# A change to a kernel

A Trainium2 kernel in Tile for eight cores. Each change is traced through the code before it is run; then its result is given, and at the end why.

## The inputs

From the reference program:

~~~python
kernel_name = 'mk_adaln_d1_jaxref_r4_0c9ad8'
~~~

The reference program's inputs, by name, type and shape, before any split over the cores:

~~~text
L0_attn_X_embed: bfloat16 [2, 4096, 256]
L0_attn_Wq: bfloat16 [256, 256]
L0_attn_bq: bfloat16 [256]
L0_attn_Wk: bfloat16 [256, 256]
L0_attn_bk: bfloat16 [256]
L0_attn_Wv: bfloat16 [256, 256]
L0_attn_bv: bfloat16 [256]
L0_attn_Wo: bfloat16 [256, 256]
L0_attn_bo: bfloat16 [256]
L0_ffn_Wg: bfloat16 [256, 8]
L0_ffn_bg: bfloat16 [8]
L0_ffn_W1: bfloat16 [8, 256, 512]
L0_ffn_b1: bfloat16 [8, 512]
L0_ffn_W2: bfloat16 [8, 512, 256]
L0_ffn_b2: bfloat16 [8, 256]
L0_ffn_gamma: bfloat16 [256]
L0_ffn_beta: bfloat16 [256]
L0_c: bfloat16 [2, 256]
L0_wmod: bfloat16 [256, 1536]
~~~

## The kernel

This version passes the check below.

~~~python
import math
import concourse.bass as bass
import concourse.tile as tile
from concourse import mybir
from concourse.masks import make_identity
F32 = mybir.dt.float32
BF16 = mybir.dt.bfloat16
I16 = mybir.dt.int16
ALU = mybir.AluOpType
ACTF = mybir.ActivationFunctionType
AX = mybir.AxisListType
PSUM = bass.MemoryType.PSUM
P = 128
D = 256
NB = 4
BT = 256
NG = 16
NE = 8
FF = 512
SLOTS_PER_BLOCK, SIDE = 76, 44
SCALE = 1.0 / 256.0
SHIFT = 40.0
LOG2E = 1.4426950408889634
QMUL = SCALE * 128.0 * LOG2E
ESC = math.log(2.0) / 128.0
SLOTS = (3, 2)
EXP_A = 0.33188182
EXP_B = 0.66855135 / 0.33188182
YBIAS = 128.0 * (127.0 + math.log2(EXP_A))
LN_EPS = 1e-5
Z_LEAST, Z_MOST = 1e-25, 1e30
ORDERED = {mybir.EngineType.PE, mybir.EngineType.DVE, mybir.EngineType.Activation, mybir.EngineType.Pool}
GROUPS = [list(range(8))]
def input_shard_spec():
    return {
        "L0_attn_X_embed": ("core_a", ("core_b", "hbm"), None),
        "L0_c": ("core_a", None),
    }
def kernel(tc: tile.TileContext, ins: dict, outs: list) -> None:
    nc = tc.nc
    with (
        tc.tile_pool(name="const", bufs=1) as cp,
        tc.tile_pool(name="blk", bufs=2) as bp,
        tc.tile_pool(name="ework", bufs=4) as ep,
        tc.tile_pool(name="work", bufs=1) as wp,
        tc.tile_pool(name="small", bufs=4) as sp,
        tc.tile_pool(name="dram", bufs=2, space=bass.MemoryType.DRAM) as dp,
        tc.tile_pool(name="psS", bufs=1, space=PSUM) as psS,
        tc.tile_pool(name="psR", bufs=1, space=PSUM) as psR,
        tc.tile_pool(name="psM", bufs=2, space=PSUM) as psM,
        nc.allow_low_precision("bf16 operands"),
        nc.allow_non_contiguous_dma("small parameter loads"),
    ):
        _body(tc, nc, ins, outs, cp, bp, ep, wp, sp, dp, psS, psR, psM)
def _body(tc, nc, ins, outs, cp, bp, ep, wp, sp, dp, psS, psR, psM):
    X = ins["L0_attn_X_embed"]
    state = {"alone": True, "n": 0}
    def view(t, shape):
        v = t[0 : shape[0], 0 : math.prod(shape[1:])]
        return v if len(shape) == 2 else v.rearrange("p (a b) -> p a b", a=shape[1])
    def score_tile():
        n = SLOTS[state["n"] % 2]
        state["n"] += 1
        return psS.tile([P, n * 512], F32, name=f"sc{n}", tag=f"sc{n}"), n
    def unit():
        return psM.tile([P, 512], F32, name="unit", tag="unit")
    def mps(shape, dt=F32):
        t = unit()[:]
        return view(t if dt == F32 else t.bitcast(dt), shape)
    x_sb = cp.tile([P, 8, D], BF16, name="x_sb")
    xv = X.rearrange("a (t p) d -> p (a t) d", p=P)
    c_col = cp.tile([P, 2], BF16, name="c_col")
    nc.scalar.dma_start(out=c_col[:], in_=ins["L0_c"].rearrange("o (k p) -> p (o k)", p=P))
    nc.sync.dma_start(out=x_sb[:, 0:2], in_=xv[:, 0:2])
    wmod = cp.tile([P, 2, 6 * D], BF16, name="wmod")
    wmv = ins["L0_wmod"].rearrange("(k p) m -> p k m", p=P)
    nc.scalar.dma_start(out=wmod[:, :, 0 : 2 * D], in_=wmv[:, :, 0 : 2 * D])
    def load_w(name, m, eng):
        t = cp.tile([P, 2, m], BF16, name=name)
        eng.dma_start(out=t[:], in_=ins[name].rearrange("(k p) m -> p k m", p=P))
        return t
    def load_col(name, eng):
        t = cp.tile([P, 2], BF16, name=name + "_col")
        eng.dma_start(out=t[:], in_=ins[name].rearrange("(k p) -> p k", p=P))
        f = cp.tile([P, 2], F32, name=name + "_f")
        nc.scalar.copy(f[:], t[:])
        return f
    wk = load_w("L0_attn_Wk", D, nc.sync)
    wq = load_w("L0_attn_Wq", D, nc.sync)
    bk_f = load_col("L0_attn_bk", nc.sync)
    bq_f = load_col("L0_attn_bq", nc.scalar)
    bv_f = load_col("L0_attn_bv", nc.sync)
    wv = load_w("L0_attn_Wv", D, nc.scalar)
    nc.scalar.dma_start(out=wmod[:, :, 2 * D :], in_=wmv[:, :, 2 * D :])
    mhalf = cp.tile([P, 2], F32, name="mhalf")
    nc.gpsimd.memset(mhalf[:], -0.5)
    ident = cp.tile([P, P], BF16, name="ident")
    make_identity(nc, ident[:])
    ones_rf = cp.tile([1, P], F32, name="ones_rf")
    nc.vector.memset(ones_rf[:], 1.0)
    ones_cf = cp.tile([P, 1], F32, name="ones_cf")
    nc.vector.memset(ones_cf[:], 1.0)
    qTs = [cp.tile([P, 8, BT], BF16, name=f"qT{i}") for i in range(2)]
    kTs = [cp.tile([P, NG, BT], BF16, name=f"kT{i}") for i in range(2)]
    nc.vector.memset(kTs[0][:], 0.0)
    nc.vector.memset(qTs[0][:], 0.0)
    wz = [cp.tile([P, 48], BF16, name=f"wz{i}") for i in range(6)]
    identf = cp.tile([P, P], F32, name="identf")
    gsum = cp.tile([P, 8], BF16, name="gsum")
    def more_constants():
        nc.gpsimd.tensor_copy(identf[:], ident[:])
        nc.vector.tensor_reduce(gsum[:], ident[:].rearrange("p (g x) -> p g x", x=16), AX.X, ALU.add)
        for t in wz:
            nc.gpsimd.memset(t[:], 0.0)
    s_col = cp.tile([P, 2], BF16, name="s_col")
    th = sp.tile([P, 2], F32, name="th")
    nc.scalar.activation(th[:], c_col[:], ACTF.Tanh, scale=0.5)
    nc.vector.tensor_scalar(th[:], th[:], 1.0, 0.5, ALU.add, ALU.mult)
    nc.vector.tensor_tensor(s_col[:], th[:], c_col[:], ALU.mult)
    def mod_cols(p0, name):
        t = cp.tile([P, 2, 2], F32, name=name)
        mp = mps([P, 2, 2])
        for n in range(2):
            for m in range(2):
                for k in range(2):
                    o = (p0 + n) * D + m * P
                    nc.tensor.matmul(
                        mp[:, n, m : m + 1], lhsT=wmod[:, k, o : o + P], rhs=s_col[:, k : k + 1],
                        start=k == 0, stop=k == 1,
                    )
        nc.vector.tensor_copy(t[:, 0], mp[:, 0])
        nc.vector.tensor_scalar(t[:, 1], mp[:, 1], 1.0, None, ALU.add)
        return t[:, 0], t[:, 1]
    sa, ca = mod_cols(0, "mod_a")
    late = {}
    def prep():
        kT0 = kTs[0]
        w1 = cp.tile([P, NE, 2, FF], BF16, name="w1")
        w2 = cp.tile([P, NE, 4, D], BF16, name="w2")
        w1v = ins["L0_ffn_W1"].rearrange("e (k p) f -> p e k f", p=P)
        w2v = ins["L0_ffn_W2"].rearrange("e (k p) d -> p e k d", p=P)
        wo = load_w("L0_attn_Wo", D, nc.sync)
        def bcast_row(name, n):
            t = cp.tile([P, n], BF16, name=name + "_bc")
            nc.gpsimd.dma_start(out=t[:], in_=ins[name][:].partition_broadcast(P))
            return t
        bo_bc = bcast_row("L0_attn_bo", D)
        bg_bc = bcast_row("L0_ffn_bg", NE)
        gam_bc = bcast_row("L0_ffn_gamma", D)
        bet_bc = bcast_row("L0_ffn_beta", D)
        yield 0
        late["wg"] = load_w("L0_ffn_Wg", NE, nc.sync)
        b2 = cp.tile([NE, D], BF16, name="b2")
        nc.sync.dma_start(out=b2[:], in_=ins["L0_ffn_b2"][:])
        b1_ld = cp.tile([NE, FF], BF16, name="b1_ld")
        nc.sync.dma_start(out=b1_ld[:], in_=ins["L0_ffn_b1"][:])
        nc.sync.dma_start(out=x_sb[:, 2:8], in_=xv[:, 2:8])
        for e in range(0, NE, 2):
            nc.gpsimd.tensor_copy(w1[:, e, 0, 0:1], kT0[:, NG - 1, 0:1])
            nc.gpsimd.tensor_copy(w2[:, e, 0, 0:1], kT0[:, NG - 1, 0:1])
            nc.sync.dma_start(out=w1[:, e : e + 2], in_=w1v[:, e : e + 2])
            nc.sync.dma_start(out=w2[:, e : e + 2], in_=w2v[:, e : e + 2])
        nc.gpsimd.memset(kTs[1][:], 0.0)
        nc.gpsimd.memset(qTs[1][:], 0.0)
        yield 0
        late["sb"], late["cb"] = mod_cols(3, "mod_b")
        yield 0
        gab = cp.tile([P, 2, D], F32, name="gab")
        gp = mps([P, 2, D])
        for n, part in enumerate((2, 5)):
            for k in range(2):
                nc.tensor.matmul(
                    gp[:, n], lhsT=s_col[:, k : k + 1].to_broadcast([P, P]),
                    rhs=wmod[:, k, part * D : (part + 1) * D], start=k == 0, stop=k == 1,
                )
        nc.vector.tensor_copy(gab[:], gp)
        yield 0
        gmag = wp.tile([P, 2, D], F32, name="gmag", bufs=1)
        gsgn = wp.tile([P, 2, D], F32, name="gsgn", bufs=1)
        nc.vector.tensor_scalar(gsgn[:], gab[:], 0.0, 2.0, ALU.is_ge, ALU.mult)
        nc.vector.tensor_scalar(gsgn[:], gsgn[:], -1.0, None, ALU.add)
        nc.vector.scalar_tensor_tensor(gmag[:], gab[:], -1.0, gab[:], ALU.mult, ALU.max)
        nc.vector.scalar_tensor_tensor(gab[:], gmag[:], 0.25, gsgn[:], ALU.max, ALU.mult)
        wo_g = cp.tile([P, 2, D], BF16, name="wo_g")
        for k in range(2):
            nc.gpsimd.tensor_tensor(wo_g[:, k], wo[:, k], gab[:, 0], ALU.mult)
        gbo = cp.tile([P, D], F32, name="gbo")
        nc.gpsimd.tensor_tensor(gbo[:], bo_bc[:], gab[:, 0], ALU.mult)
        ggam = cp.tile([P, D], F32, name="ggam")
        nc.gpsimd.tensor_tensor(ggam[:], gam_bc[:], gab[:, 1], ALU.mult)
        gbet = cp.tile([P, D], F32, name="gbet")
        nc.gpsimd.tensor_tensor(gbet[:], bet_bc[:], gab[:, 1], ALU.mult)
        bg_f = cp.tile([P, NE], F32, name="bg_f")
        nc.gpsimd.tensor_copy(bg_f[:], bg_bc[:])
        b1c = cp.tile([P, 4, NE], F32, name="b1c")
        late.update(w1=w1, w2=w2, b2=b2, wo_g=wo_g, gbo=gbo, ggam=ggam, gbet=gbet, bg_f=bg_f, b1c=b1c)
        yield 0
        tp = mps([P, 4, NE], BF16)
        for ft in range(4):
            nc.tensor.transpose(tp[:, ft], b1_ld[:, ft * P : (ft + 1) * P], ident[0:NE, 0:NE])
        nc.vector.tensor_copy(b1c[:], tp)
        yield 0
    def ln_stats(srcs, n2):
        mv = sp.tile([P, 2, 2], F32, name="mv" + n2)
        for t in range(2):
            st = sp.tile([P, 6], F32, name="st" + n2)
            nc.vector.bn_stats(st[:], srcs[t])
            nc.vector.bn_aggr(mv[:, t], st[:])
        rs = sp.tile([P, 2], F32, name="rs" + n2)
        ve = sp.tile([P, 2], F32, name="ve" + n2)
        nc.vector.tensor_scalar(ve[:], mv[:, :, 1], LN_EPS, None, ALU.add)
        nc.gpsimd.tensor_tensor(rs[:], ve[:], mhalf[:], ALU.pow)
        return mv, rs
    def to_feature_major(dst, src, sc, sh):
        tp = mps([P, 4, P], BF16)
        for k in range(2):
            for t in range(2):
                nc.tensor.transpose(tp[:, 2 * k + t], src[:, t, k * P : (k + 1) * P], ident[:])
        yield 1
        for k in range(2):
            src_k = tp[:, 2 * k : 2 * k + 2].rearrange("p a b -> p (a b)")
            if state["alone"] and k:
                nc.scalar.activation(dst[:, k], src_k, ACTF.Identity, bias=sh[:, k : k + 1], scale=sc[:, k : k + 1])
            else:
                nc.vector.tensor_scalar(dst[:, k], src_k, sc[:, k : k + 1], sh[:, k : k + 1], ALU.mult, ALU.add)
        yield 2
    blocks = [dict() for _ in range(NB)]
    def proj(j):
        b = blocks[j]
        xs = [x_sb[:, 2 * j + t] for t in range(2)]
        mv, rs = ln_stats(xs, "1")
        if j == 0:
            more_constants()
        yield 2
        yield 2
        xh = wp.tile([P, 2, D], BF16, name="xh")
        for t in range(2):
            nc.vector.tensor_scalar(xh[:, t], xs[t], mv[:, t, 0:1], rs[:, t : t + 1], ALU.subtract, ALU.mult)
        yield 2
        hT = bp.tile([P, 2, BT], BF16, name="hT")
        yield from to_feature_major(hT, xh, ca, sa)
        def project(wt, evac):
            pp = mps([P, 2, BT])
            for m in range(2):
                for k in range(2):
                    nc.tensor.matmul(pp[:, m], lhsT=wt[:, k, m * P : (m + 1) * P], rhs=hT[:, k], start=k == 0, stop=k == 1)
            yield 1
            for m in range(2):
                evac(m, pp[:, m])
            yield 0
        kT, qT = kTs[j % 2], qTs[j % 2]
        kd = dp.tile([P, 2, BT], BF16, name="kd")
        qd = dp.tile([P, 2, BT], BF16, name="qd")
        kn = wp.tile([P, 2, BT], BF16, name="kn", bufs=1)
        qn = wp.tile([P, 2, BT], BF16, name="qn", bufs=1)
        ksq = wp.tile([P, 2, BT], BF16, name="ksq", bufs=1)
        qsq = wp.tile([P, 2, BT], BF16, name="qsq", bufs=1)
        def evac_k(m, ps):
            if state["alone"] and m:
                nc.scalar.activation(kn[:, m], ps, ACTF.Identity, bias=bk_f[:, m : m + 1], scale=1.0)
            else:
                nc.vector.tensor_scalar(kn[:, m], ps, bk_f[:, m : m + 1], None, ALU.add)
            nc.sync.dma_start(out=kd[:, m], in_=kn[:, m])
        def evac_q(m, ps):
            nc.vector.tensor_scalar(qn[:, m], ps, bq_f[:, m : m + 1], QMUL, ALU.add, ALU.mult)
            (nc.scalar if state["alone"] else nc.sync).dma_start(out=qd[:, m], in_=qn[:, m])
        yield from project(wk, evac_k)
        yield from project(wq, evac_q)
        kdv = kd[:].rearrange("(g x) m l -> x m g l", x=16)
        qdv = qd[:].rearrange("(g x) m l -> x m g l", x=16)
        for i in range(2):
            for m in range(2):
                nc.sync.dma_start(out=kT[64 * i : 64 * i + 16, m * 8 : m * 8 + 8], in_=kdv[:, m])
            (nc.scalar if state["alone"] else nc.sync).dma_start(out=qT[64 * i : 64 * i + 16], in_=qdv[:, i])
        def norms():
            nc.vector.tensor_tensor(qsq[:], qn[:], qn[:], ALU.mult)
            nc.vector.tensor_tensor(ksq[:], kn[:], kn[:], ALU.mult)
            yield 2
            npm = mps([P, 64])
            for w, sq in enumerate((qsq, ksq)):
                for t in range(2):
                    for m in range(2):
                        o = w * 32 + t * 16 + m * 8
                        nc.tensor.matmul(npm[:, o : o + 8], lhsT=sq[:, m, t * P : (t + 1) * P], rhs=gsum[:], start=True, stop=True)
            yield 1
            qmx = sp.tile([P, 1], F32, name="qmx")
            nc.vector.tensor_reduce(qmx[:], npm[:, 0:32], AX.X, ALU.max)
            nb = bp.tile([P, 2 * NG], F32, name="nb")
            nc.vector.tensor_scalar(nb[:], npm[:, 32:64], -0.5 * ESC * QMUL, SHIFT, ALU.mult, ALU.add)
            yield 2
            qt = mps([1, P])
            nc.tensor.transpose(qt, qmx[:], identf[:])
            yield 1
            q1 = sp.tile([1, 1], F32, name="q1")
            nc.vector.tensor_reduce(q1[:], qt, AX.X, ALU.max)
            yield 2
            qb = mps([P, 1])
            nc.tensor.matmul(qb, lhsT=ones_rf[:], rhs=q1[:], start=True, stop=True)
            yield 1
            qbs = sp.tile([P, 1], F32, name="qbs")
            nc.vector.tensor_scalar(qbs[:], qb, -0.5 * ESC / QMUL, None, ALU.mult)
            nc.vector.tensor_scalar(nb[:], nb[:], qbs[:], None, ALU.add)
            nbd = bp.tile([P, 2 * NG], F32, name="nbd")
            nc.vector.tensor_scalar(nbd[:], nb[:], 1.0 / ESC, YBIAS, ALU.mult, ALU.add)
            b["nb"], b["nbd"], b["kT"], b["qT"] = nb, nbd, kT, qT
            yield 0
        def evac_v(m, ps):
            nc.vector.tensor_scalar(vT[:, m], ps, bv_f[:, m : m + 1], None, ALU.add)
        vT = bp.tile([P, 2, BT], BF16, name="vT")
        b["vT"] = vT
        if state["alone"]:
            yield from norms()
            yield from project(wv, evac_v)
        else:
            yield from project(wv, evac_v)
            yield from norms()
    def rsum(R, w, E, n, first, last):
        par, cbk = divmod(n, 2)
        for q in range(4):
            g = cbk * 8 + q * 2 + par
            i, s, o = g // 8, (g % 8) // 2, g % 2
            col = (s * 2 + i) * 512 + o * 256
            lo = 16 - 16 * par
            nc.tensor.matmul(
                R[32 * q : 32 * q + 32, cbk], lhsT=w[:, lo : lo + 32], rhs=E[:, col : col + 256],
                start=first and par == 0, stop=last and par == 1,
                tile_position=(0, 32 * q), skip_group_check=True,
            )
    def score(b, dst, bt, p):
        kT, qT = b["kT"], b["qT"]
        half, g = divmod(bt, NG)
        s, i = divmod(p, 2)
        nc.tensor.matmul(
            dst, lhsT=kT[64 * i : 64 * i + 64, g, half * P : (half + 1) * P],
            rhs=qT[64 * i : 64 * i + 64, 2 * s : 2 * s + 2].rearrange("p a b -> p (a b)"),
            start=True, stop=True, tile_position=(64 * i, 0),
        )
    pend = []
    ready = []
    okall = cp.tile([P, NB], F32, name="okall")
    def check_z(j, zall):
        ok = sp.tile([P, 32], F32, name="ok")
        nc.vector.tensor_scalar(ok[:], zall[:], Z_LEAST, None, ALU.is_ge)
        nc.vector.scalar_tensor_tensor(ok[:], zall[:], Z_MOST, ok[:], ALU.is_le, ALU.mult)
        nc.vector.tensor_reduce(okall[:, j : j + 1], ok[:], AX.X, ALU.min)
    def share_ok():
        okm = cp.tile([P, 8], F32, name="okm")
        oke = cp.tile([P, 8, 8], F32, name="oke")
        nc.vector.tensor_reduce(okm[:, 0:1], okall[:], AX.X, ALU.min)
        nc.vector.tensor_copy(okm[:, 1:8], okm[:, 0:1].to_broadcast([P, 7]))
        with tc.collective(replica_groups=GROUPS, shared_outs=[oke[:]], sems=1) as cc:
            (recv,) = cc.sems
            inc = cc.remote_dma_broadcast_einops(oke[:], okm[:], remote_sem=recv, repeat="R p f -> S p R f")
            cc.wait_inc(recv, inc, acquire=[oke[:]])
        return oke
    def count_ok(oke):
        okp = sp.tile([P, 1], F32, name="okp")
        nc.vector.tensor_reduce(okp[:], oke[:].rearrange("p a b -> p (a b)"), AX.X, ALU.min)
        cps = mps([1, 1])
        nc.tensor.matmul(cps, lhsT=okp[:], rhs=ones_cf[:], start=True, stop=True)
        cnt = cp.tile([1, 1], mybir.dt.int32, name="cnt")
        nc.vector.tensor_copy(cnt[:], cps)
        return cnt
    def attn_true_max(j):
        b = blocks[j]
        R = psR.tile([P, 2, BT], F32, name="R")
        b["R"] = R
        for bt in range(32):
            E = ep.tile([P, 4096], BF16, name="E", bufs=7)
            zp = sp.tile([P, 8], F32, name="zp", bufs=10)
            mx = sp.tile([P, 4], F32, name="mx")
            z1 = sp.tile([P, 1], F32, name="z1")
            for again in range(2):
                for c in range(8):
                    du = unit()
                    score(b, du[:], bt, c)
                    if not again:
                        if c == 0:
                            nc.vector.tensor_reduce(z1[:], du[:], AX.X, ALU.max)
                        else:
                            nc.vector.tensor_reduce(mx[:, 0:1], du[:], AX.X, ALU.max)
                            nc.vector.tensor_tensor(z1[:], z1[:], mx[:, 0:1], ALU.max)
                    else:
                        nc.scalar.activation(
                            E[:, c * 512 : (c + 1) * 512], du[:], ACTF.Exp, bias=mx[:, 1:2], scale=ESC,
                            accum_out=zp[:, 0:1] if c == 0 else zp[:, 1:2],
                        )
                        if c:
                            nc.vector.tensor_tensor(zp[:, 0:1], zp[:, 0:1], zp[:, 1:2], ALU.add)
                if not again:
                    nc.vector.tensor_scalar(mx[:, 1:2], z1[:], -ESC, None, ALU.mult)
            nc.vector.reciprocal(wz[bt % 4][:, 16:32], zp[:, 0:1].to_broadcast([P, 16]))
            for n in range(4):
                rsum(R, wz[bt % 4], E, n, bt == 0, bt == 31)
    def attn(j, side):
        b = blocks[j]
        nb = b["nb"]
        R = psR.tile([P, 2, BT], F32, name="R")
        b["R"] = R
        zall = bp.tile([P, 32], F32, name="zall")
        b["zall"] = zall
        nbd = b["nbd"]
        st = {"live": [iter(g) for g in side], "held": None}
        def advance(g):
            r = next(g, None)
            if r is None:
                st["live"].remove(g)
            st["held"] = g if r == 1 else None
            return r
        def step():
            late_one = None
            if st["held"] is not None:
                g = st["held"]
                if advance(g) == 2:
                    late_one = g
            for g in st["live"]:
                if g is not late_one:
                    if advance(g) is not None:
                        return
        def flush():
            if st["held"] is not None:
                advance(st["held"])
        now = [0]
        powers = []
        squares = []
        zsums, zrecs = [], []
        due, nr, nw = [], [0], [0]
        steps = [0]
        def piece():
            rec, p = powers.pop(0)
            bt = rec["bt"]
            du = unit()
            score(b, du[:], bt, p)
            quarters(2)
            yi = ep.tile([P, 512], I16, name="yi", bufs=2)
            um = ep.tile([P, 512], I16, name="um", bufs=3)
            pw = ep.tile([P, 512], I16, name="pw", bufs=4)
            w2 = ep.tile([P, 512], F32, name="w2", bufs=4)
            nc.vector.tensor_scalar(yi[:], du[:], nbd[:, bt : bt + 1], 0.0, ALU.add, ALU.max)
            square()
            nc.vector.tensor_scalar(um[:], yi[:], 127, 0x3F80, ALU.bitwise_and, ALU.bitwise_or)
            uf = um[:].bitcast(BF16)
            nc.gpsimd.tensor_tensor(w2[:], uf, uf, ALU.mult)
            nc.vector.tensor_scalar(pw[:], yi[:], 0x7F80, None, ALU.bitwise_and)
            squares.append((now[0] + 2, rec, p, pw, w2))
        def square():
            if squares and squares[0][0] <= now[0]:
                _, rec, p, pw, w2 = squares.pop(0)
                nc.vector.scalar_tensor_tensor(
                    rec["E"][:, p * 512 : (p + 1) * 512], w2[:], EXP_B, pw[:].bitcast(BF16), ALU.add, ALU.mult,
                    accum_out=rec["zp"][:, p : p + 1],
                )
                if p == 7:
                    zsums.append((now[0] + 1, rec))
        def quarters(n):
            for _ in range(n):
                if not due or due[0][0] > now[0]:
                    return
                k = nr[0]
                rsum(R, *due[0][1:], k % 4, k < 4, k >= 124)
                nr[0] += 1
                if k % 4 == 3:
                    due.pop(0)
        def slot():
            now[0] += 1
            t = now[0]
            if zrecs and zrecs[0][0] <= t:
                _, rec = zrecs.pop(0)
                w = wz[nw[0] % 6]
                nw[0] += 1
                nc.vector.reciprocal(w[:, 16:32], zall[:, rec["bt"] : rec["bt"] + 1].to_broadcast([P, 16]))
                due.append((t + 2, w, rec["E"]))
            owed = steps[0] * SLOTS_PER_BLOCK < t * SIDE and st["live"]
            done = False
            if powers and (not owed or len(powers) > 3):
                flush()
                piece()
                done = True
            if owed or not done and st["live"]:
                steps[0] += 1
                step()
            quarters(2)
            square()
            if zsums and zsums[0][0] <= t:
                _, rec = zsums.pop(0)
                nc.vector.tensor_reduce(zall[:, rec["bt"] : rec["bt"] + 1], rec["zp"][:, rec["z"]], AX.X, ALU.add)
                zrecs.append((t + 1, rec))
        bal = [0.0, 0.0]
        for bt in range(32):
            E = ep.tile([P, 4096], BF16, name="E", bufs=7)
            zp = sp.tile([P, 8], F32, name="zp", bufs=10)
            nz = 2 if bal[1] <= bal[0] else 3
            total = sum(SLOTS[(state["n"] + c) % 2] for c in range(nz))
            rec = dict(bt=bt, E=E, zp=zp, z=slice(8 - (8 - total) - nz, 8))
            p0 = 0
            for c in range(nz):
                sc, n = score_tile()
                for u in range(n):
                    score(b, sc[:, u * 512 : (u + 1) * 512], bt, p0 + u)
                k = total - nz + c
                nc.scalar.activation(
                    E[:, p0 * 512 : (p0 + n) * 512], sc[:], ACTF.Exp,
                    bias=nb[:, bt : bt + 1], scale=ESC, accum_out=zp[:, k : k + 1],
                )
                p0 += n
                bal[0] += 427 * n + 236
                slot()
            powers += [(rec, p) for p in range(total, 8)]
            if total == 8:
                zsums.append((now[0] + 2, rec))
            bal[1] += 240 + 1720 * (8 - total) + 850 * SIDE / 32
        while powers or squares or zsums or zrecs:
            slot()
        now[0] += 9
        quarters(999)
        check_z(j, zall)
        print("left", j, now, steps, bal, len(st["live"]))
        while st["live"]:
            step()
    def post(j, alone):
        b = blocks[j]
        w1, w2, b1c = late["w1"], late["w2"], late["b1c"]
        oT = wp.tile([P, 2, BT], BF16, name="oT")
        nc.vector.tensor_tensor(oT[:], b["R"][:], b["vT"][:], ALU.mult)
        xb = wp.tile([P, 2, D], F32, name="xb", bufs=1)
        for t in range(2):
            nc.gpsimd.tensor_tensor(xb[:, t], x_sb[:, 2 * j + t], late["gbo"][:], ALU.add)
        yield 2
        x1 = wp.tile([P, 2, D], F32, name="x1", bufs=1)
        ap = mps([P, 2, D])
        for t in range(2):
            for k in range(2):
                nc.tensor.matmul(ap[:, t], lhsT=oT[:, k, t * P : (t + 1) * P], rhs=late["wo_g"][:, k], start=k == 0, stop=k == 1)
        yield 1
        nc.vector.tensor_tensor(x1[:], ap, xb[:], ALU.add)
        yield 0
        mv, rs = ln_stats([x1[:, 0], x1[:, 1]], "2")
        yield 2
        yield 2
        xh = wp.tile([P, 2, D], BF16, name="xh2")
        for t in range(2):
            nc.vector.tensor_scalar(xh[:, t], x1[:, t], mv[:, t, 0:1], rs[:, t : t + 1], ALU.subtract, ALU.mult)
        yield 2
        h2 = wp.tile([P, 2, BT], BF16, name="h2")
        yield from to_feature_major(h2, xh, late["cb"], late["sb"])
        xg = wp.tile([P, 2, D], F32, name="xg", bufs=1)
        for t in range(2):
            nc.gpsimd.tensor_tensor(xg[:, t], x1[:, t], late["gbet"][:], ALU.add)
        yield 0
        gates = wp.tile([P, 2, NE], F32, name="gates")
        gatb = wp.tile([P, 2, NE], BF16, name="gatb")
        lp = mps([P, 2, NE])
        for t in range(2):
            for k in range(2):
                nc.tensor.matmul(lp[:, t], lhsT=h2[:, k, t * P : (t + 1) * P], rhs=late["wg"][:, k], start=k == 0, stop=k == 1)
        yield 1
        lg = sp.tile([P, 2, NE], F32, name="lg")
        nc.vector.tensor_tensor(lg[:], lp, late["bg_f"][:].rearrange("p (a e) -> p a e", a=1).to_broadcast([P, 2, NE]), ALU.add)
        m8 = sp.tile([P, 2, 8], F32, name="m8")
        lm = sp.tile([P, 2, NE + 1], F32, name="lm")
        for t in range(2):
            nc.vector.max(m8[:, t], lg[:, t])
        for t in range(2):
            nc.vector.tensor_scalar(lm[:, t, 0:NE], lg[:, t], m8[:, t, 0:1], None, ALU.subtract)
        nc.vector.tensor_tensor(lm[:, :, NE], m8[:, :, 1], m8[:, :, 0], ALU.subtract)
        nc.vector.memset(m8[:, :, 2:8], 3e38)
        yield 2
        ex = sp.tile([P, 2, NE + 1], F32, name="ex")
        nc.scalar.activation(ex[:], lm[:], ACTF.Exp)
        rep = sp.tile([P, 2, NE], F32, name="rep")
        for t in range(2):
            nc.vector.match_replace(rep[:, t], m8[:, t], lg[:, t], 3e38)
        nc.vector.tensor_tensor(rep[:], rep[:], lg[:], ALU.not_equal)
        yield 2
        rd = sp.tile([P, 2], F32, name="rd")
        nc.vector.tensor_scalar(rd[:], ex[:, :, NE], 1.0, None, ALU.add)
        nc.vector.reciprocal(rd[:], rd[:])
        for t in range(2):
            nc.vector.scalar_tensor_tensor(gates[:, t], ex[:, t, 0:NE], rd[:, t : t + 1], rep[:, t], ALU.mult, ALU.mult)
        nc.vector.tensor_copy(gatb[:], gates[:])
        yield 2
        y = wp.tile([P, 2, D], F32, name="y", bufs=1)
        def y_start():
            gT = wp.tile([NE, 2, P], BF16, name="gT")
            tp = mps([NE, 2, P], BF16)
            for t in range(2):
                nc.tensor.transpose(tp[:, t], gatb[:, t], ident[:])
            yield 1
            nc.vector.tensor_copy(gT[:], tp)
            yield 2
            yp = mps([P, 2, D])
            for t in range(2):
                nc.tensor.matmul(yp[:, t], lhsT=gT[:, t], rhs=late["b2"][:], start=True, stop=False, skip_group_check=True)
                for k in range(2):
                    nc.tensor.matmul(
                        yp[:, t, k * P : (k + 1) * P], lhsT=h2[:, k, t * P : (t + 1) * P], rhs=ident[:],
                        start=False, stop=True, skip_group_check=True,
                    )
            yield 1
            nc.vector.tensor_copy(y[:], yp)
            yield 0
        if not alone:
            yield from y_start()
        def up(h1, hp, e, f0):
            for a in range(2):
                for k in range(2):
                    o = (f0 + a) * P
                    nc.tensor.matmul(hp[:, a], lhsT=w1[:, e, k, o : o + P], rhs=h2[:, k], start=k == 0, stop=k == 1)
            yield 1
            for a in range(2):
                ft = f0 + a
                if alone and a:
                    nc.scalar.activation(h1[:, ft], hp[:, a], ACTF.Relu, bias=b1c[:, ft, e : e + 1], scale=1.0)
                else:
                    nc.vector.tensor_scalar(h1[:, ft], hp[:, a], b1c[:, ft, e : e + 1], 0.0, ALU.add, ALU.max)
        def down(yp, h1, e):
            for t in range(2):
                for ft in range(4):
                    nc.tensor.matmul(yp[:, t], lhsT=h1[:, ft, t * P : (t + 1) * P], rhs=w2[:, e, ft], start=ft == 0, stop=ft == 3)
            yield 1
            for t in range(2):
                nc.vector.scalar_tensor_tensor(y[:, t], yp[:, t], gates[:, t, e : e + 1], y[:, t], ALU.mult, ALU.add)
        def part(sc, n):
            return sc[:, n * 512 : (n + 1) * 512].rearrange("p (a b) -> p a b", a=2)
        pend = None
        for e in range(NE):
            h1 = wp.tile([P, 4, BT], BF16, name="h1", bufs=3)
            if alone:
                sc, _ = score_tile()
                for n in range(2):
                    yield from up(h1, part(sc, n), e, 2 * n)
                if e == 0:
                    yield from y_start()
                if pend is not None:
                    yield from down(*pend)
                pend = (unit()[:].rearrange("p (a b) -> p a b", a=2), h1, e)
            else:
                for n in range(2):
                    yield from up(h1, mps([P, 2, BT]), e, 2 * n)
                    yield 0
                if pend is not None:
                    yield from down(mps([P, 2, D]), *pend)
                    yield 0
                pend = (h1, e)
        if alone:
            yield from down(*pend)
        else:
            yield from down(mps([P, 2, D]), *pend)
            yield 0
        mv, rs = ln_stats([y[:, 0], y[:, 1]], "3")
        yield 2
        yield 2
        o = wp.tile([P, 2, D], BF16, name="o")
        for t in range(2):
            nc.vector.tensor_scalar(y[:, t], y[:, t], mv[:, t, 0:1], rs[:, t : t + 1], ALU.subtract, ALU.mult)
            e = nc.vector if alone else nc.gpsimd
            e.tensor_tensor(y[:, t], y[:, t], late["ggam"][:], ALU.mult)
            e.tensor_tensor(o[:, t], y[:, t], xg[:, t], ALU.add)
        yield 0
        every = bp.tile([P, 8, 2 * D], BF16, name="every", bufs=1)
        with tc.collective(replica_groups=GROUPS, shared_outs=[every[:]], sems=1) as cc:
            (recv,) = cc.sems
            inc = cc.remote_dma_broadcast_einops(
                every[:], o[:].rearrange("p t d -> p (t d)"), remote_sem=recv, repeat="R p f -> S p R f"
            )
            cc.wait_inc(recv, inc, acquire=[every[:]])
        out = outs[0].rearrange("n l d -> (n l) d").rearrange("(r j t p) d -> j p r t d", r=8, j=NB, t=2)
        for t in range(2):
            nc.sync.dma_start(out=out[j][:, :, t], in_=every[:].rearrange("p r (t d) -> p r t d", t=2)[:, :, t])
        yield 0
    def chain(*gens):
        for g in gens:
            yield from g
    for _ in proj(0):
        pass
    state["alone"] = False
    for j in range(NB):
        gens = [proj(j + 1)] if j + 1 < NB else []
        if j == 0:
            gens = [chain(prep(), *gens)]
        else:
            gens.append(post(j - 1, False))
        with tc.manual_schedule(engines=ORDERED):
            attn(j, gens)
    state["alone"] = True
    oke = share_ok()
    for _ in post(NB - 1, True):
        pass
    count = nc.values_load(count_ok(oke)[0:1, 0:1], min_val=0, max_val=P)
    with tc.If(count < P):
        for j in range(NB):
            for _ in proj(j):
                pass
            attn_true_max(j)
            for _ in post(j, True):
                pass
~~~

## The check

Each version is built for the chip and then run in the instruction-level simulator with its race detector on. The run must end, and the outputs must be finite and agree with the reference within bounds. A version can fail by a data race, a semaphore race, a deadlock, NaN or inf, wrong values, a read of memory that it has not written, or a refusal by the build. The simulator fills memory that was never written with NaN and refuses most reads of bytes that still belong to an earlier tile. Tile gives a tile its slot at its first write; tiles of one tag take their slots in the order in which the code first writes them, while other ready work may be reordered; a deadlock over slots is found when the kernel is built. The race detector takes semaphore waits and drains, with what follows from them, as order. Queue order serves between TensorE's matmuls and transposes, except in the row-tile case below; on another engine it does not order a compute instruction's write after an earlier compute instruction's read, whatever the distance. It also counts as data races, when nothing orders them, two engines on one PSUM bank and 32-partition quadrant, reads included; two matmuls from different row tiles of one tiling mode into one bank and quadrant; and two Pool instructions in which different Q7 cores both read or both write the same 16 partitions, the cores being counted from each operand's start partition. A wait on an engine's compute instruction covers its earlier compute instructions. Most reads of SBUF or PSUM bytes last written under another tensor's name are refused, padding included.

## Change 1, to the kernel above

~~~diff
--- before.py
+++ after.py
@@ -306,7 +306,7 @@
             yield 0
         def evac_v(m, ps):
             nc.vector.tensor_scalar(vT[:, m], ps, bv_f[:, m : m + 1], None, ALU.add)
-        vT = bp.tile([P, 2, BT], BF16, name="vT")
+        vT = bp.tile([P, 2, BT], BF16, name="vT", bufs=3)
         b["vT"] = vT
         if state["alone"]:
             yield from norms()
@@ -392,43 +392,45 @@
             nc.vector.reciprocal(wz[bt % 4][:, 16:32], zp[:, 0:1].to_broadcast([P, 16]))
             for n in range(4):
                 rsum(R, wz[bt % 4], E, n, bt == 0, bt == 31)
-    def attn(j, side):
-        b = blocks[j]
-        nb = b["nb"]
-        R = psR.tile([P, 2, BT], F32, name="R")
-        b["R"] = R
-        zall = bp.tile([P, 32], F32, name="zall")
-        b["zall"] = zall
-        nbd = b["nbd"]
-        st = {"live": [iter(g) for g in side], "held": None}
+    def attention():
+        live = []
+        held = [None]
+        now = [0]
+        powers = []
+        squares = []
+        zsums, zrecs = [], []
+        due = []
+        cur = []
+        nr, nw = [0], [0]
+        nz_of = [0] * NB
+        posts = []
+        steps = [0]
+        bal = [0.0, 0.0]
         def advance(g):
             r = next(g, None)
             if r is None:
-                st["live"].remove(g)
-            st["held"] = g if r == 1 else None
+                live.remove(g)
+            if r == 1:
+                held[0] = g
+            elif held[0] is g:
+                held[0] = None
             return r
         def step():
             late_one = None
-            if st["held"] is not None:
-                g = st["held"]
+            if held[0] is not None:
+                g = held[0]
                 if advance(g) == 2:
                     late_one = g
-            for g in st["live"]:
+            for g in list(live):
                 if g is not late_one:
                     if advance(g) is not None:
                         return
         def flush():
-            if st["held"] is not None:
-                advance(st["held"])
-        now = [0]
-        powers = []
-        squares = []
-        zsums, zrecs = [], []
-        due, nr, nw = [], [0], [0]
-        steps = [0]
+            if held[0] is not None:
+                advance(held[0])
         def piece():
             rec, p = powers.pop(0)
-            bt = rec["bt"]
+            bt, b = rec["bt"], rec["b"]
             du = unit()
             score(b, du[:], bt, p)
             quarters(2)
@@ -436,7 +438,7 @@
             um = ep.tile([P, 512], I16, name="um", bufs=3)
             pw = ep.tile([P, 512], I16, name="pw", bufs=4)
             w2 = ep.tile([P, 512], F32, name="w2", bufs=4)
-            nc.vector.tensor_scalar(yi[:], du[:], nbd[:, bt : bt + 1], 0.0, ALU.add, ALU.max)
+            nc.vector.tensor_scalar(yi[:], du[:], b["nbd"][:, bt : bt + 1], 0.0, ALU.add, ALU.max)
             square()
             nc.vector.tensor_scalar(um[:], yi[:], 127, 0x3F80, ALU.bitwise_and, ALU.bitwise_or)
             uf = um[:].bitcast(BF16)
@@ -454,69 +456,88 @@
                     zsums.append((now[0] + 1, rec))
         def quarters(n):
             for _ in range(n):
-                if not due or due[0][0] > now[0]:
+                if posts:
                     return
-                k = nr[0]
-                rsum(R, *due[0][1:], k % 4, k < 4, k >= 124)
+                j, k = divmod(nr[0], 128)
+                if k % 4 == 0:
+                    cur[:] = [d for d in due if d[0] <= now[0] and d[2]["j"] == j][:1]
+                    if not cur:
+                        return
+                    due.remove(cur[0])
+                _, w, rec = cur[0]
+                if k == 0:
+                    rec["b"]["R"] = psR.tile([P, 2, BT], F32, name="R")
+                rsum(rec["b"]["R"], w, rec["E"], k % 4, k < 4, k >= 124)
                 nr[0] += 1
-                if k % 4 == 3:
-                    due.pop(0)
+                if k == 127:
+                    posts.append((now[0] + 2, rec["j"]))
         def slot():
             now[0] += 1
             t = now[0]
+            if posts and posts[0][0] <= t:
+                j = posts.pop(0)[1]
+                if j + 1 < NB:
+                    live.insert(0, post(j, False))
+                    advance(live[0])
             if zrecs and zrecs[0][0] <= t:
                 _, rec = zrecs.pop(0)
                 w = wz[nw[0] % 6]
                 nw[0] += 1
+                zall = rec["b"]["zall"]
                 nc.vector.reciprocal(w[:, 16:32], zall[:, rec["bt"] : rec["bt"] + 1].to_broadcast([P, 16]))
-                due.append((t + 2, w, rec["E"]))
-            owed = steps[0] * SLOTS_PER_BLOCK < t * SIDE and st["live"]
+                due.append((t + 2, w, rec))
+                nz_of[rec["j"]] += 1
+                if nz_of[rec["j"]] == 32:
+                    check_z(rec["j"], zall)
+            owed = steps[0] * SLOTS_PER_BLOCK < t * SIDE and live
             done = False
             if powers and (not owed or len(powers) > 3):
                 flush()
                 piece()
                 done = True
-            if owed or not done and st["live"]:
+            if owed or not done and live:
                 steps[0] += 1
                 step()
             quarters(2)
             square()
             if zsums and zsums[0][0] <= t:
                 _, rec = zsums.pop(0)
-                nc.vector.tensor_reduce(zall[:, rec["bt"] : rec["bt"] + 1], rec["zp"][:, rec["z"]], AX.X, ALU.add)
+                nc.vector.tensor_reduce(rec["b"]["zall"][:, rec["bt"] : rec["bt"] + 1], rec["zp"][:, rec["z"]], AX.X, ALU.add)
                 zrecs.append((t + 1, rec))
-        bal = [0.0, 0.0]
-        for bt in range(32):
-            E = ep.tile([P, 4096], BF16, name="E", bufs=7)
-            zp = sp.tile([P, 8], F32, name="zp", bufs=10)
-            nz = 2 if bal[1] <= bal[0] else 3
-            total = sum(SLOTS[(state["n"] + c) % 2] for c in range(nz))
-            rec = dict(bt=bt, E=E, zp=zp, z=slice(8 - (8 - total) - nz, 8))
-            p0 = 0
-            for c in range(nz):
-                sc, n = score_tile()
-                for u in range(n):
-                    score(b, sc[:, u * 512 : (u + 1) * 512], bt, p0 + u)
-                k = total - nz + c
-                nc.scalar.activation(
-                    E[:, p0 * 512 : (p0 + n) * 512], sc[:], ACTF.Exp,
-                    bias=nb[:, bt : bt + 1], scale=ESC, accum_out=zp[:, k : k + 1],
-                )
-                p0 += n
-                bal[0] += 427 * n + 236
+        for j in range(NB):
+            b = blocks[j]
+            if j + 1 < NB:
+                live.append(chain(prep(), proj(1)) if j == 0 else proj(j + 1))
+            b["zall"] = bp.tile([P, 32], F32, name="zall")
+            for bt in range(32):
+                E = ep.tile([P, 4096], BF16, name="E", bufs=7)
+                zp = sp.tile([P, 8], F32, name="zp", bufs=10)
+                nz = 2 if bal[1] <= bal[0] and len(powers) < 3 and (j + 1 < NB or bt < 29) else 3
+                total = sum(SLOTS[(state["n"] + c) % 2] for c in range(nz))
+                rec = dict(j=j, b=b, bt=bt, E=E, zp=zp, z=slice(total - nz, 8))
+                p0 = 0
+                for c in range(nz):
+                    sc, n = score_tile()
+                    for u in range(n):
+                        score(b, sc[:, u * 512 : (u + 1) * 512], bt, p0 + u)
+                    k = total - nz + c
+                    nc.scalar.activation(
+                        E[:, p0 * 512 : (p0 + n) * 512], sc[:], ACTF.Exp,
+                        bias=b["nb"][:, bt : bt + 1], scale=ESC, accum_out=zp[:, k : k + 1],
+                    )
+                    p0 += n
+                    bal[0] += 427 * n + 236
+                    slot()
+                powers += [(rec, p) for p in range(total, 8)]
+                if total == 8:
+                    zsums.append((now[0] + 2, rec))
+                bal[1] += 240 + 1720 * (8 - total) + 850 * SIDE / 32
+            print("block", j, now, steps, bal, len(live), len(powers))
+            while j + 1 < NB and "nb" not in blocks[j + 1]:
                 slot()
-            powers += [(rec, p) for p in range(total, 8)]
-            if total == 8:
-                zsums.append((now[0] + 2, rec))
-            bal[1] += 240 + 1720 * (8 - total) + 850 * SIDE / 32
-        while powers or squares or zsums or zrecs:
+        while powers or squares or zsums or zrecs or due or live or nr[0] < NB * 128:
             slot()
-        now[0] += 9
-        quarters(999)
-        check_z(j, zall)
-        print("left", j, now, steps, bal, len(st["live"]))
-        while st["live"]:
-            step()
+        print("end", now)
     def post(j, alone):
         b = blocks[j]
         w1, w2, b1c = late["w1"], late["w2"], late["b1c"]
@@ -674,14 +695,8 @@
     for _ in proj(0):
         pass
     state["alone"] = False
-    for j in range(NB):
-        gens = [proj(j + 1)] if j + 1 < NB else []
-        if j == 0:
-            gens = [chain(prep(), *gens)]
-        else:
-            gens.append(post(j - 1, False))
-        with tc.manual_schedule(engines=ORDERED):
-            attn(j, gens)
+    with tc.manual_schedule(engines=ORDERED):
+        attention()
     state["alone"] = True
     oke = share_ok()
     for _ in post(NB - 1, True):
~~~

### Trace

1. The diff, hunk by hunk.
- `vT` goes from two slots to `bufs=3`.
- `attn(j, side)` becomes one `attention()`. `now`, `steps`, `bal`, `powers`, `squares`, `due`, `nr` and `nw` now live across all four blocks. `advance` clears `held` only for its own generator.
- `piece` takes its block from `rec["b"]`.
- `quarters` returns while `posts` is non-empty, picks only the current block's `due` entry, and creates `R` (psR, one slot) at k == 0.
- `slot` starts `post(j)`, and runs `check_z` after the 32nd reciprocal.
- The bt loop is nested in a block loop. `nz = 2` also needs `len(powers) < 3`. E keeps `bufs=7`, zp 10. The per-block drain is gone.
- The driver makes one `manual_schedule` call.

2. `R` handover. At k == 127 `posts` gets `now + 2`. `slot` then runs `advance(live[0])`, which emits `oT` reading the old `R` before `quarters` can emit the next `R` write. `quarters` returns while `posts` is set, which closes this.

3. Held units. Can two units of psM (`bufs=2`) stay unread? No generator that `attention()` runs follows a `yield 1` directly with another `yield 1`. The first stretch of `post` takes no unit and leaves `held` alone. `piece` flushes first. At most one unit is pending, so this closes.

4. `vT`, `nb`, `kTs`. proj(j+2) writes `kTs[j % 2]` only after its q evacuation, about 7 steps in, while old pieces of block j may remain. This depends on how fast `powers` drains, so the pacing has to be run.

5. Pacing in block 0. The test is `owed = steps[0] * SLOTS_PER_BLOCK < t * SIDE and live`. prep yields six times. proj(1) takes about 15 steps: 2, 2, 2, then 1→2, 1→0, 1→0, 1→0 with merging, then the norms. `live` is therefore empty at about step 21, near t = 34. After that `owed` is an empty list and `steps` stands still.

Types follow d = bal[1] − bal[0]: total 5 adds 3961.75, total 8 subtracts 2715.25, total 7 subtracts 568.25. Totals: bt0 5, bt1 8, bt2 7, bt3 8, bt4 5, bt5 7, bt6 8, bt7 5. After bt29 d = 105.5, so bt30 has total 7 and d = −462.75. bt31 then takes `nz = 2`, total 5, d = 3499, parity 0. Ten blocks-of-two and 22 of three give t = 86. `powers` ends with 31:5, 31:6, 31:7. `nb` of block 1 exists, so no drain slots are added.

6. Start of block 1. `live = [proj(2)]`, `steps` = 21, so 1596 < 87·44 = 3828 and `owed` holds for many slots. A piece then needs `len(powers) > 3`, and there are exactly 3.
- bt0, d > 0: total 8, t = 87–89, no piece.
- bt1: total 7, t = 90–92, no piece; `powers` becomes 4.
- bt2: total 8, t = 93–95. t = 93 runs piece 31:5, then 3 remain.
- bt3: d < 0, but 3 powers force `nz = 3`, total 7, t = 96–98; 4 powers.
- bt4: total 8, t = 99–101. t = 99 runs 31:6.

proj(2), traced: t = 87, 88, 89 yield 2; t = 90 yields 1; t = 91 yields 2; t = 92 yields 1; t = 93 is flushed, then q; t = 94 wv; t = 95 norms; t = 96 yields 1; t = 97 yields 2; t = 98 yields 1; t = 99 is flushed, then qb; t = 100 ends. `live` is empty from t = 101.

So 31:7 is scored at t = 101. Its `square` is due at 103 and runs there, `zsums` at 104, the reciprocal at 105 with `due.append((t + 2, ...))`. The first rsum on E of bt31 is emitted at t = 107.

This also answers step 4: proj(2) traces its DMA write of `kTs[0]` about t = 94–95, while pieces 31:6 and 31:7 of block 0 still read `kTs[0]` at t = 99 and 101. In program order those scores read block 2's k and q, so wrong values also threaten.

7. E slots. Is a slot of E free for the eighth tile? Block 0's bt31 and block 1's bt0 to bt5 make seven live tiles. Block 1's tiles cannot be released first, because `quarters` takes only entries with `d[2]["j"] == j`, still block 0.

bt5: 2 powers, d < 0, so `nz = 2`, parity 1, t = 102–103, and `powers` ends at 3. bt6 gets `nz = 3` with tiles sc2, sc3, sc2. Its first activation, traced before t = 104, writes a new E and waits for the release of bt31's E, whose rsums come at t = 107. The third score tile of bt6 reuses sc2 (`bufs=1`) and is traced before t = 106. On the ordered TensorE queue it waits for that first activation. The rsums stand behind it.

The cycle: the score waits for the activation, the activation for E's release, the release for rsums behind the score. TensorE is in `ORDERED`, so under `manual_schedule` the later rsum cannot slip past.

8. Sensitivity. Had bt31 come two slots sooner, bt0 of block 1 would still wait for `posts` at `now + 2`. With these counts that is t = 109 at the earliest, while bt7's E needs its slot at about t = 106–107. The margin fails twice, so a small miscount of steps does not open the cycle.

9. Other places. `wz` has six tiles. A reciprocal overwriting one whose rsum is not yet traced would likely come only after E blocks. zp with 10 slots is looser than E. `check_z` runs once per block, after all 32 reductions.

10. Weighing. Two faults follow from the `steps` backlog: late pieces reading an overwritten `kTs[0]`, and a cycle over E's seven slots. The slot cycle is found while the kernel is built, before any value is computed, so it is met first. The forecast is a deadlock at build.

Verdict before the run: it deadlocks (chance of passing: 7 in 100).

### Result

The version deadlocked.

~~~text
concourse.bass_interp.DeadlockException: Deadlock detected!
Tile nbd_2062 (needed by I-2063, InstTensorScalarPtr from kernel.py::304) is waiting for a slot of tag 'nbd' (without tag= or offset=, a tile's tag is its name) of pool 'blk' (bufs=2); all of that tag's slots are held by nbd_273, nbd_875.
Tile unit_2101 (needed by I-2102, InstMatmult from kernel.py::333) is waiting for a slot of tag 'unit' (without tag= or offset=, a tile's tag is its name) of pool 'psM' (bufs=2); all of that tag's slots are held by unit_2069, unit_2086.
If the tiles on a line above must be live at the same time, raise bufs= for their tag or give some of them another tag.
Core 0, ins I-2075, InstTensorScalarPtr from kernel.py::441 deadlocked waiting for instruction I-2063, InstTensorScalarPtr from kernel.py::304 to start in instruction I-2075
Core 0, ins I-2076, InstTensorScalarPtr from kernel.py::451 deadlocked waiting for instruction I-2075, InstTensorScalarPtr from kernel.py::441 to start in instruction I-2076
Core 0, ins I-2077, InstTensorScalarPtr from kernel.py::443 deadlocked waiting for instruction I-2075, InstTensorScalarPtr from kernel.py::441 to complete in instruction I-2077
Core 0, ins I-2077, InstTensorScalarPtr from kernel.py::443 deadlocked waiting for instruction I-2076, InstTensorScalarPtr from kernel.py::451 to start in instruction I-2077
Core 0, ins I-2078, InstTensorTensor from kernel.py::445 deadlocked waiting for instruction I-2077, InstTensorScalarPtr from kernel.py::443 to complete in instruction I-2078
Core 0, ins I-2079, InstTensorScalarPtr from kernel.py::446 deadlocked waiting for instruction I-2075, InstTensorScalarPtr from kernel.py::441 to complete in instruction I-2079
Core 0, ins I-2079, InstTensorScalarPtr from kernel.py::446 deadlocked waiting for instruction I-2077, InstTensorScalarPtr from kernel.py::443 to start in instruction I-2079
[cut]
~~~

## Trying a fix

The message says I-2063, the `nbd` write in `norms`, waits for a slot while nbd_273 and nbd_875 fill both. These are likely blocks 0 and 1. I-2075, the `yi` instruction of `piece`, waits behind I-2063 on VectorE. Steps 5 and 6 give the order: `steps` stops at 21 while `live` is empty, so in block 1 `owed` holds and a piece needs `len(powers) > 3`. proj(2) writes its `nbd` at t = 100; 31:7, the last reader of block 0's, comes at 101. Keeping `steps` and `powers` across blocks set it off. The same lag endangers `kTs[0]` and E. A repair can drop the backlog gained while idle and run an earlier block's pieces first. More `nbd` slots would leave `kTs[0]` overwritten. The message is cut.

~~~diff
--- before.py
+++ after.py
@@ -490,7 +490,9 @@
                 if nz_of[rec["j"]] == 32:
                     check_z(rec["j"], zall)
+            if not live:
+                steps[0] = max(steps[0], -(-t * SIDE // SLOTS_PER_BLOCK))
             owed = steps[0] * SLOTS_PER_BLOCK < t * SIDE and live
             done = False
-            if powers and (not owed or len(powers) > 3):
+            if powers and (not owed or len(powers) > 3 or powers[0][0]["j"] < state["j"]):
                 flush()
                 piece()
@@ -507,4 +509,5 @@
         for j in range(NB):
             b = blocks[j]
+            state["j"] = j
             if j + 1 < NB:
                 live.append(chain(prep(), proj(1)) if j == 0 else proj(j + 1))
~~~

Pieces 31:5 to 31:7 now come at t = 87 to 89, before proj(2) touches `kTs[0]` or `nbd`. The rsums of bt31 end near t = 96 and post(0) starts near 98, ahead of the eighth E tile. The remaining risk is slower side work: post(0) takes about 42 steps and stands before proj(2), so a later block may spin for `nb`, or two posts may overlap on one-slot tiles. The count leaves a few slots of room. Chance of passing: 72 in 100.

The patched version passed the check.

The run confirms that the patched order passes the check; it was not run on a chip. Which hunk is needed is unproven, since neither ran alone. "`steps` stops at 21" is false: with the flushed stretches counted it stops at 19, and `owed` holds all the same. The patch cures the fault and gives up the catching-up of side steps after idle slots. `slot` still inserts `post(j)` without testing that the previous `post` has ended.

## Why change 1 failed

Under `manual_schedule(engines=ORDERED)` VectorE keeps the traced order, so where a tile's last reader and the write that takes its slot are both on VectorE, the reader must be traced first. Here that reader is the `yi` instruction of a leftover piece and the write is two blocks on. In the passing kernel `while powers or squares or zsums or zrecs` emptied `powers` before the next but one `proj` existed; the change removed that drain.

On a chip. The build stops while the instructions are being ordered, so no program exists and nothing reaches a chip.

The trace in hindsight. The forecast of a deadlock was right. It was reached by a wrong cause: the reported cycle is over `nbd`, not E. Step 6 decided it, placing `proj(2)`'s end at t = 100 and piece 31:7 at t = 101; those slot numbers recount. Its `steps` = 21, from step 5, does not: with the flushed stretches counted, `proj(1)` ends at step 19, t = 32. `owed` holds all the same, since 19·76 = 1444 is below 3828.

Step 4 lists "`vT`, `nb`, `kTs`" and omits `nbd`, which `piece` reads from two slots.

Step 10 has the slot cycle "over E's seven slots" met first: false. VectorE stops at I-2063, and E is not among the printed waits; the E cycle was not run.

Step 8, "t = 109 at the earliest": with bt31 two slots sooner it is 107, so "fails twice" is unproved.

The `kTs[0]` overwrite of step 6 stands, though no run showed it. The patched version removes it by tracing the old pieces at t = 87 to 89.

To carry over. When a per-block drain is removed so that blocks overlap under a fixed engine order, list every tile the leftover work still reads, by tag and `bufs`, and check that its last reader does not stand behind the write that needs that slot, in the same queue or through a chain of waits. For a tile that is rewritten in place, such as `kTs[0]`, check that every read of the old values is traced before the rewrite; there a late read gets the new values instead of a deadlock.
